# A change to a kernel

A Trainium2 kernel in Tile. Each change is traced through the code before it is run; then its result is given, and at the end why.

## The inputs

From the reference program:

~~~python
kernel_name = 'mk_flamingo_gated_d4_seqx_r8_c030b7'
~~~

The reference program's inputs, by name, type and shape:

~~~text
x: float32 [4, 256, 256]
ctx_512: float32 [4, 256, 64]
g_xattn: float32 [4]
g_ffn: float32 [4]
L0_xattn_W_k: float32 [64, 64]
L0_xattn_b_k: float32 [64]
L0_xattn_ln_gamma: float32 [256]
L0_xattn_ln_beta: float32 [256]
L0_ffn_gate_w: float32 [256, 8]
L0_ffn_gate_b: float32 [8]
L0_ffn_expert_w: float32 [8, 256, 256]
L0_ffn_expert_b: float32 [8, 256]
L1_xattn_Wq: float32 [256, 256]
L1_xattn_Wkv_expand: float32 [512, 64]
L1_xattn_Wout: float32 [256, 256]
L1_ffn_w_gate: float32 [1024, 256]
L1_ffn_w_up: float32 [1024, 256]
L1_ffn_w_down: float32 [256, 1024]
L2_xattn_Wq: float32 [64, 64]
L2_xattn_Wk: float32 [64, 64]
L2_xattn_gamma_raw: float32 []
L2_ffn_w12: float32 [8, 256, 256]
L2_ffn_w3: float32 [8, 256, 128]
L2_ffn_router_w: float32 [8, 256]
L2_ffn_expert_bias: float32 [8]
L2_ffn_sw1: float32 [1024, 256]
L2_ffn_sw2: float32 [1024, 256]
L2_ffn_sw3: float32 [256, 1024]
L3_ffn_W_router: float32 [8, 256]
L3_ffn_W_sgate: float32 [1, 256]
L3_ffn_Ws_gate_up: float32 [256, 1408]
L3_ffn_Ws_down: float32 [704, 256]
L3_ffn_We_gate_up: float32 [8, 256, 352]
L3_ffn_We_down: float32 [8, 176, 256]
~~~

## The kernel

This version passes the check below. Parts that the changes do not touch are left out, as marked.

~~~python
from contextlib import ExitStack, contextmanager
import numpy as np
import concourse.bass as bass
import concourse.tile as tile
from concourse import mybir
from concourse._compat import with_exitstack
from concourse.masks import make_identity
F32 = mybir.dt.float32
BF16 = mybir.dt.bfloat16
U32 = mybir.dt.uint32
AF = mybir.ActivationFunctionType
ALU = mybir.AluOpType
AX = mybir.AxisListType
PSUM = bass.MemoryType.PSUM
P = 128
B, S, D, C = 4, 256, 256, 64
NT = B * S // P
HT = NT // 2
TH = HT * P
KC = D // P
E = 8
H1, D1 = 16, 16
# ... lines 23 to 29 left out
ROUND = 12582912.0
NEG = -1.0e30
LOWEST = -3.0e38
# ... lines 33 to 37 left out
CW_END = CW_K2 + C
CHUNKS2S = [P] * (SH2 // P)
CHUNKS3S = [min(P, SH3 - c) for c in range(0, SH3, P)]
NB = (2 * B * S + E * (P - 1)) // P
@with_exitstack
def flamingo(ctx: ExitStack, tc: tile.TileContext, a: dict, out: bass.AP):
    nc = tc.nc
    const = ctx.enter_context(tc.tile_pool(name="const", bufs=1))
    wpool = ctx.enter_context(tc.tile_pool(name="wpool", bufs=11))
    xtp = ctx.enter_context(tc.tile_pool(name="xtp", bufs=2))
    xnp = ctx.enter_context(tc.tile_pool(name="xnp", bufs=10))
    tmp = ctx.enter_context(tc.tile_pool(name="tmp", bufs=4))
    small = ctx.enter_context(tc.tile_pool(name="small", bufs=4))
    pools = {}
    @contextmanager
    def psum(stage, singles, doubles):
        with ExitStack() as both:
            for n, bufs in ((1, singles), (2, doubles)):
                if bufs:
                    pools[n] = both.enter_context(
                        tc.tile_pool(name=f"ps{n}_{stage}", bufs=bufs, space=PSUM, reuse_waits="tile")
                    )
            yield
    def bank(dtype=F32):
        return pools[1].tile([P, 512 if dtype == F32 else 1024], dtype, tag="b1", name="b1")
    def banks():
        return pools[2].tile([P, 2, 512], F32, tag="b2", name="b2")
    stage = ctx.enter_context(ExitStack())
    stage.enter_context(psum("l0", 4, 2))
    def sm(shape, name, dtype=F32):
        return small.tile([P, *shape], dtype, tag=name, name=name)
    def t512(name):
        return tmp.tile([P, 512], F32, tag="t512", name=name)
    turn = [0]
    def evac(dst, src):
        turn[0] ^= 1
        if turn[0]:
            nc.vector.tensor_copy(dst, src)
        else:
            nc.scalar.copy(dst, src)
    def weights(src, width):
        w = wpool.tile([P, 1024], F32, tag="w", name="w")
        nc.sync.dma_start(w[:, :width], src)
        return w
    x = []
    xv = a["x"].rearrange("b (t p) d -> (b t) p d", p=P)
    for t in range(NT):
        xt = const.tile([P, D], F32, tag=f"x{t}", name=f"x{t}")
        nc.sync.dma_start(xt, xv[t])
        x.append(xt)
    ctxA = const.tile([C + 1, B * S], F32, tag="ctxA", name="ctxA")
    nc.sync.dma_start(ctxA, a["ctxA"])
    cw = const.tile([C + 1, CW_END], F32, tag="cw", name="cw")
    nc.sync.dma_start(cw, a["cw"])
    gates = const.tile([P, 2, 4], F32, tag="gates", name="gates")
    nc.sync.dma_start(gates[:, 0, :], a["g_xattn"].partition_broadcast(P))
    nc.sync.dma_start(gates[:, 1, :], a["g_ffn"].partition_broadcast(P))
    rows = const.tile([P, 2, D], F32, tag="rows", name="rows")
    nc.sync.dma_start(rows[:, 0, :], a["ln_gamma"].partition_broadcast(P))
    nc.sync.dma_start(rows[:, 1, :], a["ln_beta"].partition_broadcast(P))
    router = const.tile([P, KC, 3 * E + 1], F32, tag="router", name="router")
    nc.sync.dma_start(router, a["router"])
    rbias = const.tile([P, 2, E], F32, tag="rbias", name="rbias")
    nc.sync.dma_start(rbias[:, 0, :], a["gate_b"].partition_broadcast(P))
    nc.sync.dma_start(rbias[:, 1, :], a["expert_bias"].partition_broadcast(P))
    gam = const.tile([P, 1], F32, tag="gam", name="gam")
    nc.sync.dma_start(gam, a["gamma_raw"].partition_broadcast(P))
    had = const.tile([P, P], F32, tag="had", name="had")
    nc.sync.dma_start(had, a["hadamard"])
    ident = const.tile([P, P], F32, tag="ident", name="ident")
    make_identity(nc, ident)
    identb = const.tile([P, P], BF16, tag="identb", name="identb")
    nc.vector.tensor_copy(identb, ident)
    ones = const.tile([P, P], F32, tag="ones", name="ones")
    nc.gpsimd.memset(ones, 1.0)
    neghalf = const.tile([P, HT], F32, tag="neghalf", name="neghalf")
    nc.gpsimd.memset(neghalf, -0.5)
    iota = const.tile([P, E], F32, tag="iota", name="iota")
    nc.gpsimd.iota(iota, [[1, E]], base=0, channel_multiplier=0, allow_small_or_imprecise_dtypes=True)
    cmask = const.tile([P, 2, 3, P], BF16, tag="cmask", name="cmask")
# ... lines 118 to 127 left out
    zero = const.tile([P, D], F32, tag="zero", name="zero")
# ... lines 129 to 132 left out
    onesb = const.tile([P, P], BF16, tag="onesb", name="onesb")
    nc.gpsimd.memset(onesb, 1.0)
    before = const.tile([P, P], BF16, tag="before", name="before")
# ... lines 136 to 138 left out
    lower = const.tile([P, E, E], F32, tag="lower", name="lower")
# ... lines 140 to 144 left out
    block = const.tile([P, NB], F32, tag="block", name="block")
    nc.gpsimd.iota(block, [[1, NB]], base=0, channel_multiplier=0, allow_small_or_imprecise_dtypes=True)
    part = const.tile([P, 1], F32, tag="part", name="part")
    nc.gpsimd.iota(part, [[1, 1]], base=0, channel_multiplier=1, allow_small_or_imprecise_dtypes=True)
    def gate(kind, layer):
        return gates[:, kind, layer : layer + 1]
    def layernorm(h):
        mv = sm([HT, 2], "ln_mv")
        for i in range(HT):
            st = sm([6], "ln_st")
            nc.vector.bn_stats(st, x[h * HT + i])
            nc.vector.bn_aggr(mv[:, i, :], st)
        ve = sm([HT], "ln_ve")
        nc.vector.tensor_scalar_add(ve, mv[:, :, 1], 1e-5)
        rstd = sm([HT], "ln_rstd")
        nc.gpsimd.tensor_tensor(rstd, ve, neghalf, ALU.pow)
        tiles = []
        for i in range(HT):
            xn = xnp.tile([P, D], F32, tag="xn", name="xn")
            nc.vector.tensor_scalar(
                xn, x[h * HT + i], mv[:, i, 0:1], rstd[:, i : i + 1], ALU.subtract, ALU.mult
            )
            tiles.append(xn)
        return tiles
    def transposed(tiles):
        xt = xtp.tile([P, KC, TH], F32, tag="xnT", name="xnT")
        for kc in range(KC):
            pt = bank()
            for i, xn in enumerate(tiles):
                nc.tensor.transpose(pt[:, i * P : (i + 1) * P], xn[:, kc * P : (kc + 1) * P], ident)
            evac(xt[:, kc, :], pt)
        return xt
    def project(dst, lhs, rhs):
        for kc in range(KC):
            nc.tensor.matmul(dst, lhs(kc), rhs(kc), start=kc == 0, stop=kc == KC - 1)
    def route(xt, c0, n):
        pl = bank()[:, : HT * n].rearrange("p (t e) -> p t e", e=n)
        for i in range(HT):
            project(
                pl[:, i, :], lambda kc: xt[:, kc, i * P : (i + 1) * P], lambda kc: router[:, kc, c0 : c0 + n]
            )
        return pl
    def in_order():
        return tc.manual_schedule(engines={mybir.EngineType.PE})
    def top2(vals, hot):
        m8 = sm([HT, E], "top_m8")
        i8 = sm([HT, E], "top_i8", U32)
        for i in range(HT):
            nc.vector.max(out=m8[:, i, :], in_=vals[:, i, :])
            nc.vector.max_index(out=i8[:, i, :], in_max=m8[:, i, :], in_values=vals[:, i, :])
        at = sm([HT, 2], "top_at")
        nc.vector.tensor_copy(at, i8[:, :, 0:2])
        io = iota.unsqueeze(1).to_broadcast([P, HT, E])
        for n in range(2):
            nc.vector.tensor_tensor(hot[:, n], io, at[:, :, n : n + 1].to_broadcast([P, HT, E]), ALU.is_equal)
    class Dispatch:
        def __init__(self, name, pool, hot, combine):
            self.name, self.pool = name, pool
            mask = self.sm([NT + 1, E], "d_mask", BF16)
            nc.gpsimd.memset(mask[:, NT, :], 0.0)
            nc.vector.tensor_add(mask[:, :NT, :], hot[:, 0], hot[:, 1])
            pr = bank()[:, : (NT + 1) * E].rearrange("p (t e) -> p t e", e=E)
            for t in (NT, *range(NT)):
                r = (t + 1) % (NT + 1)
                nc.tensor.matmul(
                    pr[:, r:, :], onesb, mask[:, t : t + 1, :].to_broadcast([P, NT + 1 - r, E]),
                    start=t == NT, stop=False, skip_group_check=True,
                )
            nc.tensor.matmul(pr, before, mask, start=False, stop=True, skip_group_check=True)
            nb = self.sm([E], "d_nb")
            nc.vector.tensor_scalar(nb, pr[:, NT, :], 1.0 / P, 0.5 - 0.5 / P, ALU.mult, ALU.add)
            nc.vector.tensor_scalar_add(nb, nb, ROUND)
            nc.vector.tensor_scalar(nb, nb, ROUND, None, ALU.subtract)
            before_e = self.sm([E, E], "d_before")
            nc.vector.tensor_mul(before_e, lower, nb.unsqueeze(1).to_broadcast([P, E, E]))
            first = self.sm([E], "d_first")
            nc.vector.tensor_reduce(first, before_e, AX.X, ALU.add)
            end = self.sm([E], "d_end")
            nc.vector.tensor_add(end, first, nb)
            nc.vector.tensor_scalar_mul(first, first, float(P))
            place = self.sm([NT, E], "d_place")
            nc.vector.tensor_tensor(place, pr[:, :NT, :], first.unsqueeze(1).to_broadcast([P, NT, E]), ALU.add)
            pick = self.sm([2, NT, E], "d_pick")
            nc.vector.tensor_mul(pick, hot, place.unsqueeze(1).to_broadcast([P, 2, NT, E]))
            at = self.sm([2, NT], "d_at")
            nc.vector.tensor_reduce(at, pick, AX.X, ALU.add)
            self.at = self.sm([2, NT], "d_row", U32)
            nc.vector.tensor_copy(self.at, at)
            ended = self.sm([NB, E], "d_ended")
            nc.vector.tensor_tensor(
                ended, block.unsqueeze(2).to_broadcast([P, NB, E]), end.unsqueeze(1).to_broadcast([P, NB, E]),
                ALU.is_ge,
            )
            of = self.sm([NB], "d_expert")
            nc.vector.tensor_reduce(of, ended, AX.X, ALU.add)
            nc.vector.tensor_scalar(of, of, float(E - 1), float(P), ALU.min, ALU.mult)
            self.of = self.sm([NB], "d_of", U32)
            nc.vector.tensor_scalar(self.of, of, part, None, ALU.add)
            nc.vector.tensor_mul(pick, hot, combine.unsqueeze(1).to_broadcast([P, 2, NT, E]))
            self.coef = self.sm([2, NT], "d_coef")
            nc.vector.tensor_reduce(self.coef, pick, AX.X, ALU.add)
        def sm(self, shape, name, dtype=F32):
            return self.pool.tile([P, *shape], dtype, tag=name, name=name, bufs=1)
        def indices(self, ap):
            return bass.IndirectOffsetOnAxis(ap=ap, axis=0)
        def send(self, tiles):
            for t, xn in enumerate(tiles):
                for n in range(2):
                    sent = nc.gpsimd.indirect_dma_start(
                        out=rows_in, out_offset=self.indices(self.at[:, n, t : t + 1]), in_=xn, in_offset=None
                    )
                    if t + n:
                        tc.declare_no_dep(sent.ins, group=self.name, reason="all pairs have rows of their own")
                    tc.add_to_no_dep_group(self.name, sent.ins)
        def experts(self, src, ff, parts):
            hs = ff // parts
            state = {}
            def load(n):
                w = self.pool.tile([P, KC * 2 * ff + parts * D], F32, tag="d_w", name="d_w", bufs=6)
# ... lines 264 to 266 left out
                xb = self.pool.tile([P, D], F32, tag="d_x", name="d_x", bufs=6)
# ... lines 268 to 271 left out
                xbT = self.pool.tile([P, KC, P], F32, tag="d_xT", name="d_xT", bufs=3)
                evac(xbT.rearrange("p k t -> p (k t)"), pt)
                state[n] = w, xbT
            def up(n):
                w, xbT = state[n]
                pg = bank()[:, : 2 * ff]
                project(pg, lambda kc: xbT[:, kc, :], lambda kc: w[:, kc * 2 * ff : (kc + 1) * 2 * ff])
                hb = self.pool.tile([P, ff], F32, tag="d_h", name="d_h", bufs=3)
                nc.scalar.activation(hb, pg[:, :ff], AF.Silu)
                nc.vector.tensor_mul(hb, hb, pg[:, ff:])
                state[n] = w, hb
            def turn_round(n):
                w, hb = state[n]
                pt = bank()[:, : parts * P]
                for c in range(parts):
                    nc.tensor.transpose(pt[:hs, c * P : (c + 1) * P], hb[:, c * hs : (c + 1) * hs], ident)
                hbT = self.pool.tile([P, parts * P], F32, tag="d_hT", name="d_hT", bufs=3)
                evac(hbT[:hs], pt[:hs])
                state[n] = w, hbT
            def down(n):
                w, hbT = state.pop(n)
                po = bank()[:, :D]
                for c in range(parts):
                    c0 = KC * 2 * ff + c * D
                    nc.tensor.matmul(
                        po, hbT[:hs, c * P : (c + 1) * P], w[:hs, c0 : c0 + D], start=c == 0, stop=c == parts - 1
                    )
                y = self.pool.tile([P, D], F32, tag="d_y", name="d_y", bufs=4)
                evac(y, po)
                nc.sync.dma_start(rows_out[n * P : (n + 1) * P, :], y)
# ... lines 302 to 305 left out
        def collect(self):
            for t in range(NT):
                for n in range(2):
                    y = self.pool.tile([P, D], F32, tag="d_yt", name="d_yt", bufs=8)
                    nc.gpsimd.indirect_dma_start(
                        out=y, out_offset=None, in_=rows_out, in_offset=self.indices(self.at[:, n, t : t + 1])
                    )
                    add_scaled(t, y, self.coef[:, n, t : t + 1])
    def add_scaled(t, val, scale):
        nc.vector.scalar_tensor_tensor(x[t], val, scale, x[t], ALU.mult, ALU.add)
    def swiglu(dst, w, hs, xt):
        pg = banks()
        for side in range(2):
            project(
                pg[:hs, side, :],
                lambda kc: w[:, (side * KC + kc) * hs : (side * KC + kc + 1) * hs],
                lambda kc: xt[:, kc, :],
            )
        sil = t512("sil")
        nc.scalar.activation(sil[:hs, :], pg[:hs, 0, :], AF.Silu)
        nc.vector.tensor_mul(dst, pg[:hs, 1, :], sil[:hs, :])
    def shared_weights(name, sizes):
        return [(weights(a[name + "_s"][j, :, : 4 * hs + D], 4 * hs + D), hs) for j, hs in enumerate(sizes)]
    def shared_ffn(pool, ws, h, xt, scale):
        hT = pool.tile([P, len(ws), TH], F32, tag="hT", name="hT")
# ... lines 331 to 341 left out
    def moe_ffn(pool, name, sizes, router, scale, ff, parts, early):
        ws = shared_weights(name, sizes)
        hot = pool.tile([P, 2, NT, E], F32, tag="hot", name="hot", bufs=1)
        combine = pool.tile([P, NT, E], F32, tag="combine", name="combine", bufs=1)
# ... lines 346 to 367 left out
    with tc.tile_pool(name="l0a", bufs=1) as lp:
        kvT = lp.tile([C, B * S], F32, tag="kvT", name="kvT")
# ... lines 370 to 375 left out
        kvn = lp.tile([P, NT, C], F32, tag="kvn", name="kvn")
# ... lines 377 to 383 left out
        for h in range(2):
            xt = transposed(layernorm(h))
            sim = lp.tile([P, HT, S], F32, tag="sim", name="sim", bufs=2)
# ... lines 387 to 430 left out
    graph = const.tile([P, NT, S], F32, tag="graph", name="graph")
    def graph_rows(pool, qkT2, t, rows_of):
# ... lines 433 to 437 left out
        sim = pool.tile([P, S], F32, tag="g_sim", name="g_sim")
        sig = pool.tile([P, S], F32, tag="g_sig", name="g_sig")
        nc.vector.tensor_copy(sim, ps)
        nc.scalar.activation(sig, ps, AF.Sigmoid, scale=1.0 / 16.0)
        left = sim
        for k in range(0, TOPK2, 8):
            m8 = sm([8], "g_m8")
            nc.vector.max(out=m8, in_=left)
            if k + 8 < TOPK2:
                work = pool.tile([P, S], F32, tag="g_work", name="g_work")
# ... lines 448 to 453 left out
    def graph_batch(b, al):
        for it in range(2):
            pt = bank()[:, :S]
            for jt in range(2):
                nc.tensor.transpose(pt[:, jt * P : (jt + 1) * P], al[:, jt, it * P : (it + 1) * P], ident)
            nc.vector.tensor_add(graph[:, 2 * b + it, :], al[:, it, :], pt)
    with tc.tile_pool(name="l0f", bufs=2) as lp:
        eb = lp.tile([P, E * D], F32, tag="eb", name="eb", bufs=1)
        nc.sync.dma_start(eb, a["expert_b"].partition_broadcast(P))
        qkT2 = lp.tile([C, 2, B * S], F32, tag="qkT2", name="qkT2", bufs=1)
# ... lines 464 to 469 left out
        for h in range(2):
            xt = transposed(layernorm(h))
            pl = route(xt, 0, E)
            lg = sm([HT, E], "r_lg")
            nc.vector.tensor_add(lg, pl, rbias[:, 0:1, :].to_broadcast([P, HT, E]))
# ... lines 475 to 479 left out
            for i in range(HT):
                t = h * HT + i
                re = lp.tile([P, E, D], F32, tag="re", name="re")
                for j in range(E // 2):
                    pe = bank()
                    project(
                        pe, lambda kc: xt[:, kc, i * P : (i + 1) * P],
                        lambda kc: ws[j][:, kc * 2 * D : (kc + 1) * 2 * D],
                    )
                    be = t512("be0")
                    nc.vector.tensor_add(be, pe, eb[:, j * 2 * D : (j + 1) * 2 * D])
                    for e in (2 * j, 2 * j + 1):
                        nc.scalar.activation(
                            re[:, e, :], be[:, (e % 2) * D : (e % 2 + 1) * D], AF.Relu, scale=half[:, i, e : e + 1]
                        )
                for n in (4, 2, 1):
                    nc.gpsimd.tensor_add(re[:, :n, :], re[:, :n, :], re[:, n : 2 * n, :])
                add_scaled(t, re[:, 0, :], gate(1, 0))
                if t % 2 == 0:
                    al = lp.tile([P, 2, S], F32, tag="al", name="al")
# ... lines 500 to 502 left out
    with tc.tile_pool(name="l1", bufs=1) as l1:
        wq1 = [l1.tile([P, 2 * FF1], BF16, tag=f"wq1_{n}", name=f"wq1_{n}") for n in range(3)]
        mw = l1.tile([P, 3], F32, tag="mw", name="mw")
        rmw = l1.tile([P, 3], F32, tag="rmw", name="rmw")
        def ternary():
            part = sm([3, 2], "w_part")
            raw = [[weights(a[f"l1_w{n}"][j], FF1) for j in range(2)] for n in range(3)]
            for n in range(3):
                for j in range(2):
                    nc.vector.tensor_reduce(
                        part[:, n, j : j + 1], raw[n][j], AX.X, ALU.add, apply_absolute_value=True
                    )
            psum = bank()
            nc.tensor.matmul(psum[:, :6], ones, part.rearrange("p n j -> p (n j)"), start=True, stop=True)
            nc.vector.tensor_reduce(
                mw, psum[:, :6].rearrange("p (n j) -> p n j", j=2), AX.X, ALU.add
            )
            nc.vector.tensor_scalar(mw, mw, 1.0 / (FF1 * D), 1e-5, ALU.mult, ALU.max)
            nc.vector.reciprocal(rmw, mw)
            for n in range(3):
                for j in range(2):
                    w = raw[n][j]
                    nc.vector.tensor_scalar(w, w, rmw[:, n : n + 1], 1.0, ALU.mult, ALU.min)
                    nc.vector.tensor_scalar(w, w, -1.0, ROUND, ALU.max, ALU.add)
                    nc.vector.tensor_scalar(
                        wq1[n][:, j * FF1 : (j + 1) * FF1], w, ROUND, None, ALU.subtract
                    )
        stage.close()
        with tc.tile_pool(name="l1a", bufs=2) as lp, psum("l1a", 8, 0):
            wq = weights(a["l1_wq"], KC * 4 * P)
            wo = weights(a["l1_wo"], KC * D)
            kT = lp.tile([P, 4, B * S], F32, tag="kT1", name="kT1", bufs=1)
            for j in range(4):
                for h in range(2):
# ... lines 537 to 540 left out
                    )
                    evac(kT[:, j, h * TH : (h + 1) * TH], pk)
            vw = H1 * (D1 + 1)
            va = lp.tile([P, NT, H1, 32], F32, tag="va1", name="va1", bufs=1)
            nc.gpsimd.memset(va, 0.0)
            for t in range(NT):
                pk = bank()[:, :vw]
                nc.tensor.matmul(
                    pk, ctxA[:, t * P : (t + 1) * P], cw[:, CW_V1 : CW_V1 + vw], start=True, stop=True
                )
                evac(va[:, t, :, : D1 + 1], pk.rearrange("p (h d) -> p h d", d=D1 + 1))
            cms = []
            for n in range(2):
                cm = lp.tile([P, 2, 4, 4, 32], F32, tag=f"cm1_{n}", name=f"cm1_{n}", bufs=1)
                nc.gpsimd.memset(cm, 0.0)
                cms.append(cm)
            ternary()
            def group(n):
                return slice(32 * n, 32 * (n + 1))
            def masked(side):
                pn = [bank() for _ in range(4)]
                for n in range(4):
                    nc.tensor.matmul(
                        pn[n][:, : 3 * P].rearrange("p (a k) -> p a k", a=3)[:, 0::2, :], identb,
                        cmask[:, side, 0::2, :], start=True, stop=False,
                    )
                return pn
            def maxima(b):
                tok = slice((b % 2) * S, (b % 2 + 1) * S)
                qT = lp.tile([P, 4, S], F32, tag="qT1", name="qT1")
                for j in range(4):
                    pq = bank()[:, :S]
                    project(
                        pq, lambda kc: wq[:, kc * 512 + j * P : kc * 512 + (j + 1) * P], lambda kc: xt[:, kc, tok]
                    )
                    evac(qT[:, j, :], pq)
                m3 = lp.tile([P, 4, 4, 3], F32, tag="m31", name="m31")
                for j in range(4):
                    pn = masked(0)
                    for n in range(4):
                        nc.tensor.matmul(
                            pn[n][:, :P], qT[group(n), j, :P], kT[group(n), j, b * S : b * S + P],
                            start=False, stop=True,
                        )
                    for n in range(4):
                        nc.tensor.matmul(
                            pn[n][:, P : 3 * P], qT[group(n), j, P:], kT[group(n), j, b * S : (b + 1) * S],
                            start=False, stop=True, skip_group_check=True,
                        )
                    for n in range(4):
                        nc.vector.tensor_reduce(
                            m3[:, j, n, :], pn[n][:, : 3 * P].rearrange("p (a k) -> p a k", a=3), AX.X, ALU.max,
                            negate=True,
                        )
                    if j < 3:
                        yield None
                cm = cms[b % 2]
                nc.vector.tensor_copy(cm[:, 0, :, :, D1], m3[:, :, :, 0])
                nc.vector.tensor_tensor(cm[:, 1, :, :, D1], m3[:, :, :, 1], m3[:, :, :, 2], ALU.min)
                for qt in range(2):
                    pt = bank()
                    for j in range(4):
                        nc.tensor.transpose(
                            pt[:, j * P : (j + 1) * P], cm[:, qt, j].rearrange("p g c -> p (g c)"), ident
                        )
                    qv = qT[:, :, qt * P : (qt + 1) * P]
                    nc.vector.tensor_add(qv, qv, pt.rearrange("p (j q) -> p j q", j=4))
                yield qT
            def attended(b, qT):
                att = [lp.tile([P, H1, D1], F32, tag=f"att1_{qt}", name=f"att1_{qt}") for qt in range(2)]
                for j in range(4):
                    pn = masked(1)
                    for n in range(4):
                        nc.tensor.matmul(
                            pn[n][:, : 2 * P], kT[group(n), j, b * S : b * S + P], qT[group(n), j, :],
                            start=False, stop=True, skip_group_check=True,
                        )
                    for n in range(4):
                        nc.tensor.matmul(
                            pn[n][:, 2 * P : 3 * P], kT[group(n), j, b * S + P : (b + 1) * S], qT[group(n), j, P:],
                            start=False, stop=True,
                        )
                    pT = lp.tile([P, 4, 3 * P], F32, tag="pT1", name="pT1", bufs=3)
                    for n in range(4):
                        nc.scalar.activation(pT[:, n, :], pn[n][:, : 3 * P], AF.Exp, scale=0.25)
                    yield
                    if j % 2 == 0:
                        acc = bank().rearrange("p (j q) -> p j q", j=2)
                    for n in range(4):
                        nc.tensor.matmul(
                            acc[group(n), j % 2, :], va[:, 2 * b, 4 * j + n, :], pT[:, n, : 2 * P],
                            start=True, stop=False,
                        )
                    for n in range(4):
                        nc.tensor.matmul(
                            acc[group(n), j % 2, P:], va[:, 2 * b + 1, 4 * j + n, :], pT[:, n, 2 * P :],
                            start=False, stop=True,
                        )
                    if j % 2 == 0:
                        continue
                    oT = lp.tile([P, 2, S], F32, tag="oT1", name="oT1")
                    evac(oT, acc)
                    pt = bank()
                    for qt in range(2):
                        for jj in range(2):
                            c = (2 * qt + jj) * P
                            nc.tensor.transpose(pt[:, c : c + P], oT[:, jj, qt * P : (qt + 1) * P], ident)
                    ov = pt.rearrange("p (q h c) -> p q h c", q=2, h=8)
                    rec = sm([2, 8, 1], "a1_rec")
                    nc.vector.reciprocal(rec, ov[:, :, :, D1 : D1 + 1])
                    for qt in range(2):
                        nc.vector.tensor_mul(
                            att[qt][:, 4 * (j - 1) : 4 * (j + 1), :], ov[:, qt, :, :D1],
                            rec[:, qt].to_broadcast([P, 8, D1]),
                        )
                for qt in range(2):
                    attf = att[qt].rearrange("p h d -> p (h d)")
                    pt = bank()[:, :D]
                    for kc in range(KC):
                        nc.tensor.transpose(pt[:, kc * P : (kc + 1) * P], attf[:, kc * P : (kc + 1) * P], ident)
                    attT = lp.tile([P, D], F32, tag="attT1", name="attT1")
                    evac(attT, pt)
                    po = bank()[:, :D]
                    project(po, lambda kc: attT[:, kc * P : (kc + 1) * P], lambda kc: wo[:, kc * D : (kc + 1) * D])
                    add_scaled(2 * b + qt, po, gate(0, 1))
            behind = None
            for b in range(B + 1):
                if b < B and b % 2 == 0:
                    xt = transposed(layernorm(b // 2))
                ahead = maxima(b) if b < B else iter(())
                qT = None
                for _ in range(4):
                    qT = next(ahead, None)
                    if behind is not None:
                        next(behind)
                if behind is not None:
                    next(behind, None)
                behind = attended(b, qT) if b < B else None
        stage.enter_context(psum("l1f", 4, 2))
        with tc.tile_pool(name="l1f", bufs=2) as lp:
            gdn = l1.tile([P, 1], F32, tag="gdn", name="gdn")
            nc.vector.tensor_scalar(gdn, mw[:, 2:3], gate(1, 1), 1.0 / 128.0, ALU.mult, ALU.mult)
            def rounded(dst, src, scale, work):
                nc.vector.tensor_scalar(work, src, scale, ROUND, ALU.mult, ALU.add)
                nc.vector.tensor_scalar(dst, work, ROUND, 127.0, ALU.subtract, ALU.min)
            for h in range(2):
                tiles = layernorm(h)
                amax = sm([HT], "q_amax")
                for i in range(HT):
                    nc.vector.tensor_reduce(
                        amax[:, i : i + 1], tiles[i], AX.X, ALU.max, apply_absolute_value=True
                    )
                nc.vector.tensor_scalar_max(amax, amax, 1e-5)
# ... lines 694 to 700 left out
                for i in range(HT):
                    q = lp.tile([P, D], BF16, tag="xq", name="xq", bufs=4)
                    rounded(q, tiles[i], qs[:, i : i + 1], tiles[i])
                    xq.append(q)
                    diag = t512("diag")[:, :P]
                    nc.vector.tensor_scalar_mul(diag, ident, dq[:, i : i + 1])
                    nc.tensor.matmul(psb[:, i * P : (i + 1) * P], ones, diag, start=True, stop=True)
                sbc = t512("sbc")
                evac(sbc, psb)
                xqT = lp.tile([P, KC, TH], BF16, tag="xqT", name="xqT")
                for kc in range(KC):
                    pt = bank(BF16)
                    for i in range(HT):
                        nc.tensor.transpose(pt[:, i * P : (i + 1) * P], xq[i][:, kc * P : (kc + 1) * P], identb)
                    evac(xqT[:, kc, :], pt[:, :TH])
                z = lp.tile([P, FF1 // P, TH], F32, tag="z", name="z", bufs=3)
                for c in range(FF1 // P):
                    pg = banks()
                    for n in range(2):
                        project(
                            pg[:, n, :],
                            lambda kc: wq1[n][:, kc * FF1 + c * P : kc * FF1 + (c + 1) * P],
                            lambda kc: xqT[:, kc, :],
                        )
                    gs = t512("gs1")
                    nc.vector.tensor_mul(gs, pg[:, 0, :], sbc)
                    nc.scalar.activation(gs, gs, AF.Silu, scale=mw[:, 0:1])
                    nc.vector.tensor_mul(z[:, c, :], pg[:, 1, :], gs)
                for s in (1, 2, 4):
                    zn = lp.tile([P, FF1 // P, TH], F32, tag="z", name="z", bufs=3)
# ... lines 731 to 737 left out
                for i in range(HT):
# ... lines 739 to 744 left out
                    hm = sm([1], "q_hm")
                    nc.vector.tensor_reduce(hm, pf, AX.XY, ALU.max, apply_absolute_value=True)
                    nc.vector.tensor_scalar(hm, hm, cs[:, i : i + 1], 1e-5, ALU.mult, ALU.max)
                    hs = sm([1], "q_hs")
                    nc.vector.reciprocal(hs, hm)
                    nc.vector.tensor_scalar(hs, hs, cs[:, i : i + 1], 128.0, ALU.mult, ALU.mult)
                    work = lp.tile([P, FF1], F32, tag="hwork", name="hwork")
                    hq = lp.tile([P, FF1], BF16, tag="hq", name="hq")
# ... lines 753 to 756 left out
                    hqT = lp.tile([P, FF1], BF16, tag="hqT", name="hqT")
                    evac(hqT, pt)
                    po = bank()[:, :D]
                    for c in range(FF1 // P):
                        nc.tensor.matmul(
# ... lines 762 to 768 left out
    cg = const.tile([P, 2], F32, tag="cg", name="cg")
# ... lines 770 to 777 left out
    with tc.tile_pool(name="l2f", bufs=2) as lp:
        def router2(h, xt, hot, combine):
            nc.scalar.activation(combine, route(xt, E, E), AF.Sigmoid)
            sel = sm([HT, E], "r_lg")
            nc.vector.tensor_add(sel, combine, rbias[:, 1:2, :].to_broadcast([P, HT, E]))
            top2(sel, hot)
# ... lines 784 to 791 left out
    with tc.tile_pool(name="l3a", bufs=2) as lp, psum("l3a", 8, 0):
        kT = lp.tile([P, 2, B * S], F32, tag="kT3", name="kT3", bufs=1)
        nc.sync.dma_start(kT, a["l3_kT"])
        va = lp.tile([P, NT, KV3, 32], F32, tag="va3", name="va3", bufs=1)
        nc.sync.dma_start(va, a["l3_v"])
        pads = []
        for n in range(4):
            pad = lp.tile([P, 2, G3, 4, 32], F32, tag=f"pad3_{n}", name=f"pad3_{n}", bufs=1)
            nc.gpsimd.memset(pad, 0.0)
            pads.append(pad)
        def queries(qT, ah, qt, pad):
            pt = bank()
            for g in range(G3):
                nc.tensor.transpose(
                    pt[:, g * P : (g + 1) * P], pad[:, ah, g].rearrange("p k c -> p (k c)"), ident
                )
            evac(qT[:, ah, :, qt * P : (qt + 1) * P], pt.rearrange("p (g q) -> p g q", g=G3))
        def group(k):
            return slice(32 * k, 32 * (k + 1))
        class Maxima:
            def __init__(self, b):
                self.b = b
                self.units = [(ah, qt, g0) for ah in range(2) for qt in range(2) for g0 in (0, 2)]
                self.qT = lp.tile([P, 2, G3, S], F32, tag="qT3", name="qT3")
                self.qm = lp.tile([P, 2, G3, S], F32, tag="qm3", name="qm3")
                self.pads = pads[2 * (b % 2) : 2 * (b % 2) + 2]
                for qt, pad in enumerate(self.pads):
                    if b > 1:
                        nc.gpsimd.memset(pad[:, :, :, :, D3], 0.0)
                    for ah in range(2):
                        src = tiles[2 * (b % 2) + qt].rearrange("p (a k g d) -> p a g k d", a=2, k=4, g=G3)
                        nc.gpsimd.tensor_copy(pad[:, ah, :, :, :D3], src[:, ah])
                    for ah in range(2):
                        queries(self.qT, ah, qt, pad)
            def score(self, u, k, pn, half):
                ah, qt, g0 = self.units[u]
                nc.tensor.matmul(
                    pn[:, half * S : (half + 1) * S], self.qT[group(k), ah, g0 + half, qt * P : (qt + 1) * P],
                    kT[group(k), ah, self.b * S : (self.b + 1) * S], start=True, stop=True,
                )
            def reduce(self, u, k, pn):
                ah, qt, g0 = self.units[u]
                nc.vector.tensor_reduce(
                    self.pads[qt][:, ah, g0 : g0 + 2, k, D3], pn.rearrange("p (g s) -> p g s", g=2),
                    AX.X, ALU.max, negate=True,
                )
            def late(self, u):
                ah, qt, g0 = self.units[u]
                if g0:
                    queries(self.qm, ah, qt, self.pads[qt])
        class Sums:
            def __init__(self, b, qm):
                self.b, self.qm = b, qm
                self.units = [(ah, g0, kt) for ah in range(2) for g0 in (0, 2) for kt in range(2)]
                self.att = [lp.tile([P, H3, D3], F32, tag=f"att3_{qt}", name=f"att3_{qt}") for qt in range(2)]
                self.pT = {}
            def score(self, u, k, pn):
                ah, g0, kt = self.units[u]
                c = self.b * S + kt * P
                nc.tensor.matmul(
                    pn, kT[group(k), ah, c : c + P], self.qm[group(k), ah, g0 : g0 + 2, :], start=True, stop=True
                )
            def reduce(self, u, k, pn):
                if u not in self.pT:
                    self.pT[u] = lp.tile([P, 4, 2 * S], F32, tag="pT3", name="pT3", bufs=3)
                nc.scalar.activation(self.pT[u][:, k, :], pn, AF.Exp, scale=D3**-0.5)
            def sum(self, u):
                ah, g0, kt = self.units[u]
                if kt == 0:
                    self.acc = bank()
                pT = self.pT.pop(u)
                for k in range(4):
                    nc.tensor.matmul(
                        self.acc[group(k), :], va[:, 2 * self.b + kt, 4 * ah + k, :], pT[:, k, :],
                        start=kt == 0, stop=kt == 1,
                    )
                if kt:
                    self.oT = lp.tile([P, 2, S], F32, tag="oT3", name="oT3")
                    evac(self.oT.rearrange("p g q -> p (g q)"), self.acc)
            def late(self, u):
                ah, g0, kt = self.units[u]
                if kt == 0:
                    return
                pt = bank()
                for qt in range(2):
                    for g in range(2):
                        c = (2 * qt + g) * P
                        nc.tensor.transpose(pt[:, c : c + P], self.oT[:, g, qt * P : (qt + 1) * P], ident)
                ov = pt.rearrange("p (q g k c) -> p q k g c", q=2, g=2, k=4)
                rec = sm([2, 4, 2, 1], "a3_rec")
                nc.vector.reciprocal(rec, ov[:, :, :, :, D3 : D3 + 1])
                nc.vector.tensor_scalar_mul(rec, rec, gate(0, 3))
                for qt in range(2):
                    to = self.att[qt].rearrange("p (a k g) d -> p a k g d", a=2, k=4)[:, ah, :, g0 : g0 + 2, :]
                    nc.vector.tensor_mul(to, ov[:, qt, :, :, :D3], rec[:, qt].to_broadcast([P, 4, 2, D3]))
                if u == len(self.units) - 1:
                    for qt in range(2):
                        xt = x[2 * self.b + qt]
                        nc.gpsimd.tensor_add(xt, xt, self.att[qt].rearrange("p h d -> p (h d)"))
        def matmul_set(m, mk, s, sk, u):
            ms, ss = {k: bank() for k in mk}, {k: bank() for k in sk}
            for k in mk:
                m.score(u, k, ms[k], 0)
            for k in sk:
                s.score(u, k, ss[k])
            for k in mk:
                m.score(u, k, ms[k], 1)
            for k in mk:
                m.reduce(u, k, ms[k])
            for k in sk:
                s.reduce(u, k, ss[k])
# ... lines 903 to 935 left out
    with tc.tile_pool(name="l3f", bufs=2) as lp:
        sgate = lp.tile([P, NT], F32, tag="sgate", name="sgate", bufs=1)
        def router3(h, xt, hot, combine):
            pl = route(xt, 2 * E, E + 1)
            nmax = sm([HT], "r_max")
# ... lines 941 to 951 left out
        def scale3(h, i):
            return sgate[:, h * HT + i : h * HT + i + 1]
# ... lines 954 to 957 left out
def _kc(w):
    n = w.shape[1]
    return w.reshape(KC, P, n).transpose(1, 0, 2).reshape(P, KC * n)
def _chunks(up_gate, down, sizes):
    gate, up = up_gate
    out = np.zeros((len(sizes), P, 4 * max(sizes) + D), np.float32)
    c = 0
    for j, hs in enumerate(sizes):
        out[j, :, : 2 * hs] = _kc(gate[:, c : c + hs])
        out[j, :, 2 * hs : 4 * hs] = _kc(up[:, c : c + hs])
        out[j, :hs, 4 * hs : 4 * hs + D] = down[c : c + hs]
        c += hs
    return out
def _blocks(up, down):
    n = up.shape[2]
    out = np.zeros((E, P, KC * n + down.shape[1] * D), np.float32)
    out[:, :, : KC * n] = up.reshape(E, KC, P, n).transpose(0, 2, 1, 3).reshape(E, P, KC * n)
    out[:, : down.shape[2], KC * n :] = down.transpose(0, 2, 1, 3).reshape(E, down.shape[2], -1)
    return out.reshape(E * P, -1)
# ... lines 977 to 982 left out
    wkv, wq = i["L1_xattn_Wkv_expand"], i["L1_xattn_Wq"]
# ... lines 984 to 1004 left out
    va = np.zeros((B * S, KV3, 32), np.float32)
# ... lines 1006 to 1039 left out
def kernel(**inputs):
# ... lines 1041 to 1044 left out
    args = {
        n: nc.dram_tensor(f"in_{n}_dram", v.shape, mybir.dt.from_np(v.dtype), kind="ExternalInput").ap()
        for n, v in arrays.items()
    }
    out = nc.dram_tensor("out_dram", (B, S, D), F32, kind="ExternalOutput").ap()
# ... lines 1050 to 1054 left out
~~~

## The check

Each version is built for the chip and then run in the instruction-level simulator with its race detector on. The run must end, and the outputs must be finite and agree with the reference within bounds. A version can fail by a data race, a semaphore race, a deadlock, NaN or inf, wrong values, a read of memory that it has not written, or a refusal by the build. The simulator fills memory that was never written with NaN and refuses most reads of bytes that still belong to an earlier tile. Tile gives a tile its slot at its first write; tiles of one tag take their slots in the order in which the code first writes them, while other ready work may be reordered; a deadlock over slots is found when the kernel is built. The race detector takes semaphore waits and drains, with what follows from them, as order. Queue order serves between TensorE's matmuls and transposes, except in the row-tile case below; on another engine it does not order a compute instruction's write after an earlier compute instruction's read, whatever the distance. It also counts as data races, when nothing orders them, two engines on one PSUM bank and 32-partition quadrant, reads included; two matmuls from different row tiles of one tiling mode into one bank and quadrant; and two Pool instructions in which different Q7 cores both read or both write the same 16 partitions, the cores being counted from each operand's start partition. A wait on an engine's compute instruction covers its earlier compute instructions. Most reads of SBUF or PSUM bytes last written under another tensor's name are refused, padding included.

## Change 1, to the kernel above

~~~diff
--- before.py
+++ after.py
@@ -551,7 +551,7 @@
                 evac(va[:, t, :, : D1 + 1], pk.rearrange("p (h d) -> p h d", d=D1 + 1))
             cms = []
             for n in range(2):
-                cm = lp.tile([P, 2, 4, 4, 32], F32, tag=f"cm1_{n}", name=f"cm1_{n}", bufs=1)
+                cm = lp.tile([P, 2, 4, 32], F32, tag=f"cm1_{n}", name=f"cm1_{n}", bufs=1)
                 nc.gpsimd.memset(cm, 0.0)
                 cms.append(cm)
             ternary()
@@ -565,17 +565,20 @@
                         cmask[:, side, 0::2, :], start=True, stop=False,
                     )
                 return pn
-            def maxima(b):
-                tok = slice((b % 2) * S, (b % 2 + 1) * S)
-                qT = lp.tile([P, 4, S], F32, tag="qT1", name="qT1")
-                for j in range(4):
-                    pq = bank()[:, :S]
-                    project(
-                        pq, lambda kc: wq[:, kc * 512 + j * P : kc * 512 + (j + 1) * P], lambda kc: xt[:, kc, tok]
-                    )
-                    evac(qT[:, j, :], pq)
-                m3 = lp.tile([P, 4, 4, 3], F32, tag="m31", name="m31")
-                for j in range(4):
+            class Maxima:
+                def __init__(self, b, xt):
+                    self.b = b
+                    tok = slice((b % 2) * S, (b % 2 + 1) * S)
+                    self.qT = lp.tile([P, 4, S], F32, tag="qT1", name="qT1")
+                    for j in range(4):
+                        pq = bank()[:, :S]
+                        project(
+                            pq, lambda kc: wq[:, kc * 512 + j * P : kc * 512 + (j + 1) * P],
+                            lambda kc: xt[:, kc, tok],
+                        )
+                        evac(self.qT[:, j, :], pq)
+                def score(self, j):
+                    b, qT = self.b, self.qT
                     pn = masked(0)
                     for n in range(4):
                         nc.tensor.matmul(
@@ -587,28 +590,28 @@
                             pn[n][:, P : 3 * P], qT[group(n), j, P:], kT[group(n), j, b * S : (b + 1) * S],
                             start=False, stop=True, skip_group_check=True,
                         )
+                    m3 = lp.tile([P, 4, 3], F32, tag="m31", name="m31")
                     for n in range(4):
                         nc.vector.tensor_reduce(
-                            m3[:, j, n, :], pn[n][:, : 3 * P].rearrange("p (a k) -> p a k", a=3), AX.X, ALU.max,
+                            m3[:, n, :], pn[n][:, : 3 * P].rearrange("p (a k) -> p a k", a=3), AX.X, ALU.max,
                             negate=True,
                         )
-                    if j < 3:
-                        yield None
-                cm = cms[b % 2]
-                nc.vector.tensor_copy(cm[:, 0, :, :, D1], m3[:, :, :, 0])
-                nc.vector.tensor_tensor(cm[:, 1, :, :, D1], m3[:, :, :, 1], m3[:, :, :, 2], ALU.min)
-                for qt in range(2):
-                    pt = bank()
-                    for j in range(4):
+                    cm = cms[j % 2]
+                    nc.vector.tensor_copy(cm[:, 0, :, D1], m3[:, :, 0])
+                    nc.vector.tensor_tensor(cm[:, 1, :, D1], m3[:, :, 1], m3[:, :, 2], ALU.min)
+                def late(self, j):
+                    pt = bank()[:, :S]
+                    for qt in range(2):
                         nc.tensor.transpose(
-                            pt[:, j * P : (j + 1) * P], cm[:, qt, j].rearrange("p g c -> p (g c)"), ident
-                        )
-                    qv = qT[:, :, qt * P : (qt + 1) * P]
-                    nc.vector.tensor_add(qv, qv, pt.rearrange("p (j q) -> p j q", j=4))
-                yield qT
-            def attended(b, qT):
-                att = [lp.tile([P, H1, D1], F32, tag=f"att1_{qt}", name=f"att1_{qt}") for qt in range(2)]
-                for j in range(4):
+                            pt[:, qt * P : (qt + 1) * P], cms[j % 2][:, qt].rearrange("p g c -> p (g c)"), ident
+                        )
+                    nc.vector.tensor_add(self.qT[:, j, :], self.qT[:, j, :], pt)
+            class Sums:
+                def __init__(self, b, qT):
+                    self.b, self.qT = b, qT
+                    self.att = [lp.tile([P, H1, D1], F32, tag=f"att1_{qt}", name=f"att1_{qt}") for qt in range(2)]
+                def score(self, j):
+                    b, qT = self.b, self.qT
                     pn = masked(1)
                     for n in range(4):
                         nc.tensor.matmul(
@@ -620,62 +623,91 @@
                             pn[n][:, 2 * P : 3 * P], kT[group(n), j, b * S + P : (b + 1) * S], qT[group(n), j, P:],
                             start=False, stop=True,
                         )
-                    pT = lp.tile([P, 4, 3 * P], F32, tag="pT1", name="pT1", bufs=3)
+                    self.pT = lp.tile([P, 4, 3 * P], F32, tag="pT1", name="pT1", bufs=3)
                     for n in range(4):
-                        nc.scalar.activation(pT[:, n, :], pn[n][:, : 3 * P], AF.Exp, scale=0.25)
-                    yield
+                        nc.scalar.activation(self.pT[:, n, :], pn[n][:, : 3 * P], AF.Exp, scale=0.25)
+                    return self.pT
+                def sum(self, j, pT):
+                    b = self.b
                     if j % 2 == 0:
-                        acc = bank().rearrange("p (j q) -> p j q", j=2)
+                        self.acc = bank().rearrange("p (j q) -> p j q", j=2)
                     for n in range(4):
                         nc.tensor.matmul(
-                            acc[group(n), j % 2, :], va[:, 2 * b, 4 * j + n, :], pT[:, n, : 2 * P],
+                            self.acc[group(n), j % 2, :], va[:, 2 * b, 4 * j + n, :], pT[:, n, : 2 * P],
                             start=True, stop=False,
                         )
                     for n in range(4):
                         nc.tensor.matmul(
-                            acc[group(n), j % 2, P:], va[:, 2 * b + 1, 4 * j + n, :], pT[:, n, 2 * P :],
+                            self.acc[group(n), j % 2, P:], va[:, 2 * b + 1, 4 * j + n, :], pT[:, n, 2 * P :],
                             start=False, stop=True,
                         )
+                    if j % 2:
+                        self.oT = lp.tile([P, 2, S], F32, tag="oT1", name="oT1")
+                        evac(self.oT, self.acc)
+                def late(self, j):
                     if j % 2 == 0:
-                        continue
-                    oT = lp.tile([P, 2, S], F32, tag="oT1", name="oT1")
-                    evac(oT, acc)
+                        return
                     pt = bank()
                     for qt in range(2):
                         for jj in range(2):
                             c = (2 * qt + jj) * P
-                            nc.tensor.transpose(pt[:, c : c + P], oT[:, jj, qt * P : (qt + 1) * P], ident)
+                            nc.tensor.transpose(pt[:, c : c + P], self.oT[:, jj, qt * P : (qt + 1) * P], ident)
                     ov = pt.rearrange("p (q h c) -> p q h c", q=2, h=8)
                     rec = sm([2, 8, 1], "a1_rec")
                     nc.vector.reciprocal(rec, ov[:, :, :, D1 : D1 + 1])
                     for qt in range(2):
                         nc.vector.tensor_mul(
-                            att[qt][:, 4 * (j - 1) : 4 * (j + 1), :], ov[:, qt, :, :D1],
+                            self.att[qt][:, 4 * (j - 1) : 4 * (j + 1), :], ov[:, qt, :, :D1],
                             rec[:, qt].to_broadcast([P, 8, D1]),
                         )
-                for qt in range(2):
-                    attf = att[qt].rearrange("p h d -> p (h d)")
-                    pt = bank()[:, :D]
-                    for kc in range(KC):
-                        nc.tensor.transpose(pt[:, kc * P : (kc + 1) * P], attf[:, kc * P : (kc + 1) * P], ident)
-                    attT = lp.tile([P, D], F32, tag="attT1", name="attT1")
-                    evac(attT, pt)
-                    po = bank()[:, :D]
-                    project(po, lambda kc: attT[:, kc * P : (kc + 1) * P], lambda kc: wo[:, kc * D : (kc + 1) * D])
-                    add_scaled(2 * b + qt, po, gate(0, 1))
-            behind = None
-            for b in range(B + 1):
-                if b < B and b % 2 == 0:
-                    xt = transposed(layernorm(b // 2))
-                ahead = maxima(b) if b < B else iter(())
-                qT = None
-                for _ in range(4):
-                    qT = next(ahead, None)
-                    if behind is not None:
-                        next(behind)
-                if behind is not None:
-                    next(behind, None)
-                behind = attended(b, qT) if b < B else None
+                def turn(self):
+                    self.attT = []
+                    for qt in range(2):
+                        attf = self.att[qt].rearrange("p h d -> p (h d)")
+                        pt = bank()[:, :D]
+                        for kc in range(KC):
+                            nc.tensor.transpose(
+                                pt[:, kc * P : (kc + 1) * P], attf[:, kc * P : (kc + 1) * P], ident
+                            )
+                        attT = lp.tile([P, D], F32, tag="attT1", name="attT1")
+                        evac(attT, pt)
+                        self.attT.append(attT)
+                def output(self):
+                    for qt in range(2):
+                        attT = self.attT[qt]
+                        po = bank()[:, :D]
+                        project(
+                            po, lambda kc: attT[:, kc * P : (kc + 1) * P], lambda kc: wo[:, kc * D : (kc + 1) * D]
+                        )
+                        add_scaled(2 * self.b + qt, po, gate(0, 1))
+            with in_order():
+                steps = 4 * (B + 1)
+                plan = [([], []) for _ in range(steps + 5)]
+                xt = transposed(layernorm(0))
+                mx, sums, following = Maxima(0, xt), None, None
+                for n in range(steps + 5):
+                    b, j = divmod(n, 4)
+                    if j == 0 and 0 < n <= steps:
+                        sums = Sums(b - 1, mx.qT) if n < steps else None
+                        mx, following = following, None
+                    if mx is not None:
+                        mx.score(j)
+                        plan[n + 1][1].append(lambda m=mx, j=j: m.late(j))
+                    for todo in plan[n][0]:
+                        todo()
+                    if sums is not None:
+                        pT = sums.score(j)
+                        plan[n + 1][0].append(lambda s=sums, j=j, pT=pT: s.sum(j, pT))
+                        plan[n + 1][1].append(lambda s=sums, j=j: s.late(j))
+                        if j == 3:
+                            plan[n + 2][1].append(sums.turn)
+                            plan[n + 3][1].append(sums.output)
+                    for todo in plan[n][1]:
+                        todo()
+                    if j == 1 and b + 1 < B:
+                        if b % 2:
+                            xt = transposed(layernorm((b + 1) // 2))
+                        following = Maxima(b + 1, xt)
         stage.enter_context(psum("l1f", 4, 2))
         with tc.tile_pool(name="l1f", bufs=2) as lp:
             gdn = l1.tile([P, 1], F32, tag="gdn", name="gdn")
~~~

### Trace

1. Hunks in order.
 - `cm` goes from `[P, 2, 4, 4, 32]` to `[P, 2, 4, 32]`, still two tiles, `cms[0]` and `cms[1]`, each with `bufs=1`.
 - `maxima` becomes class `Maxima`: tag `qT1` and the `pq` banks in `__init__`, four `pn` banks in `score`, and `m31` now per `j` as `[P, 4, 3]`.
 - `late(j)` transposes `cms[j % 2]` into one bank and adds it to `self.qT[:, j, :]`.
 - `attended` becomes `Sums`, with `score`, `sum`, `late`, `turn` and `output`; tags `pT1`, `acc` (b1), `oT1`, `att1_*`, `attT1`.
 - The generator loop becomes a 25-step loop under `in_order()`, with `plan` lists and a `following` object built at `j == 1`.

2. Indices of the loop. `steps = 20`, so `plan` has 25 entries, 0 to 24.
 - n=0 scores `Maxima(0)`, j=0. n=1 creates `Maxima(1)`. n=4 sets `sums = Sums(0, ...)` and `mx = Maxima(1)`.
 - n=5 (b=1, `b % 2` true) makes a new `xt` and `Maxima(2)`. n=9 creates `Maxima(3)`; n=13 creates none.
 - n=16 sets `Sums(3)` and `mx = None`. n=20 sets `sums = None`.
 - The furthest append is `plan[22]` at n=19, inside the list. The default arguments `m=mx`, `j=j`, `s=sums`, `pT=pT` bind at creation. Closed.

3. The new `cm` shapes. `cm[:, 0, :, D1]` is [128, 4], as is `m3[:, :, 0]`. `cms[j % 2][:, qt]` flattens to 4*32 = 128 columns, so the transpose output is [128, 128] at `qt * P`, and the sum into `self.qT[:, j, :]` is [128, 256] on both sides. Columns other than `D1` keep the zero from `nc.gpsimd.memset(cm, 0.0)`. VectorE reads one PSUM operand there, which the Trainium skill's PSUM page allows. Legal.

4. Is `cms[j % 2]` overwritten before `late(j)` reads it? `late(j)` is traced at step n+1 after `score(j+1)`, which writes the other tile; `score(j+2)` writes this one at n+2, later in code, and Tile orders that write after the read. The order of j across b keeps alternating (3 then 0). Values hold.

5. Does `Sums.score(j)` see the maxima? For b=0, `late(0)` is traced at n=1 and `late(3)` at n=4 in `plan[4][1]`. `Sums(0).score(0)` at n=4 reads only slice 0, and `score(3)` comes at n=7. The reads follow their writes.

6. How many `qT1` tiles live at once? `lp` is opened with `bufs=2`, and `self.qT = lp.tile([P, 4, S], F32, tag="qT1", name="qT1")` gives no `bufs` of its own, so there are two slots.
 - qT(0) is first written at n=0, qT(1) at n=1. Both slots are taken.
 - qT(2) is first written by `evac(self.qT[:, j, :], pq)` in `Maxima(2)`, created at n=5.
 - The last reader of qT(0) is `Sums(0).score(3)`, traced at n=7. The release of a tile depends on all its accessors, so qT(2) gets no slot before the matmuls of n=7 finish.
 In the old loop `maxima(b)` was advanced only alongside `attended(b - 1)`, so two tiles sufficed. Now construction runs three steps ahead, and a third is wanted.

7. Is that merely a delay? The projections of `Maxima(2)` need no `qT1` slot, so TensorE can run them; each writes a `pq = bank()[:, :S]`. The four evacuations all target qT(2) and all wait, so four b1 banks stay occupied until n=7's scores are done. The pool is `psum("l1a", 8, 0)`: eight b1 banks.

8. Other banks held as n=6 starts. `sum(0)` ran at n=5 from `plan[5][0]` and took `self.acc = bank()...`. That bank is released only after `evac(self.oT, self.acc)` in `sum(1)`, in `plan[6][0]`. The code of n=6 traces `mx.score(j)` before `plan[6][0]`. Held: 4 `pq` + 1 `acc` = 5, leaving 3.

9. `Maxima(1).score(2)` at n=6 calls `masked(0)`, which does `pn = [bank() for _ in range(4)]` and writes all four with the mask matmuls before any product of q and k. Three get a bank; the fourth waits.
 - The first three cannot be released: their later matmuls and `tensor_reduce` follow the fourth mask matmul in the TensorE order that `in_order()` keeps with `tc.manual_schedule(engines={mybir.EngineType.PE})`.
 - `acc` cannot be released: `sum(1)` lies behind the same matmul.
 - The `pq` banks cannot be released: their evacuations want qT(0)'s slot, which needs n=7.
 Nine banks are wanted of eight, and the waits form a cycle.

10. Could reordering of TensorE break the cycle? Suppose `sum(1)` ran early and freed the first `acc`. Then four banks remain beside `pq`, and n=6 gets through. At n=7, `sum(2)` takes a new `acc` (`plan[7][0]`) before `Sums(0).score(3)` asks for four more. b1 tiles are first written in code order, so `acc` comes first; 4 + 1 + 4 = 9 again, and `acc` needs `sum(3)`, which needs that very score's `pT`. The cycle closes here as well, so it does not depend on how strict the manual order is.

11. Do earlier steps escape? At n=1 `Maxima(1)` finds the second `qT1` slot free, so its four `pq` banks drain. At n=5 `transposed(layernorm(1))` uses banks evacuated to `xnT`, whose second slot of two is enough. The first trip into trouble is n=5 to n=6.

12. Remaining places, briefly. `attT1` is written twice per `turn` with two slots and read in `output` one step later; the next `turn` is four steps on. `pT1` has three slots, each read one step after it is written. `oT1` is read by `late` in the same step as its evacuation. `att1_*` have two slots each. None adds a fault.

13. Weighing. The certain fault is the slot cycle: qT(2) waits for qT(0), whose last reads lie behind matmuls that need banks held by qT(2)'s own unevacuated projections. It involves no data value and should be met when the schedule is built, before any simulation. The forecast is a deadlock over slots.

Verdict before the run: it deadlocks (chance of passing: 3 in 100).

### Result

The version deadlocked.

~~~text
DeadlockException: Deadlock detected!
Tile w_6005 (needed by I-6006, InstDMACopy from kernel.py::80) is waiting for a slot of tag 'w' (without tag= or offset=, a tile's tag is its name) of pool 'wpool' (bufs=11); all of that tag's slots are held by w_1218, w_1220, w_3283, w_3285, w_3287, w_3289, w_3291, w_3293, w_3295, w_3297, w_6003.
Tile qT1_1642 (needed by I-1646, InstTensorCopy from kernel.py::77) is waiting for a slot of tag 'qT1' (without tag= or offset=, a tile's tag is its name) of pool 'l1a' (bufs=2); all of that tag's slots are held by qT1_1359, qT1_1426.
Tile b1_1662 (needed by I-1666, InstMatmult from kernel.py::563) is waiting for a slot of tag 'b1' (without tag= or offset=, a tile's tag is its name) of pool 'ps1_l1a' (bufs=8); all of that tag's slots are held by b1_1570, b1_1643, b1_1647, b1_1651, b1_1655, b1_1659, b1_1660, b1_1661.
If the tiles on a line above must be live at the same time, raise bufs= for their tag or give some of them another tag.
  line 1082, in kernel: with tile.TileContext(nc) as tc:
~~~

## Trying a fix

Steps 6 to 9 found it: `qT1_1642` is `Maxima(2)`'s, held out by `qT1_1359` and `qT1_1426`. `b1_1570` is `acc`, `b1_1643` to `b1_1655` the four `pq` banks, `b1_1659` to `b1_1661` three mask banks, and `b1_1662` the fourth. A third `qT1` slot is needed.

~~~diff
--- before.py
+++ after.py
@@ -570,5 +570,5 @@
                     self.b = b
                     tok = slice((b % 2) * S, (b % 2 + 1) * S)
-                    self.qT = lp.tile([P, 4, S], F32, tag="qT1", name="qT1")
+                    self.qT = lp.tile([P, 4, S], F32, tag="qT1", name="qT1", bufs=3)
                     for j in range(4):
                         pq = bank()[:, :S]
~~~

With three slots `Maxima(2)` evacuates its four `pq` banks at once. `Maxima(3)`, built at n=9, takes the slot last read at n=7, so three suffice. The slot adds 4 KiB per partition, while the two smaller `cm` tiles return 6 KiB. In TensorE order the score banks drain through VectorE or ScalarE, leaving `acc` harmless. A fault in the new order that the deadlock hid is the remaining risk, and a small one. Chance of passing: 90 in 100.

The patched version passed the check.

The pass confirms that a third `qT1` slot closes the deadlock and that neither values nor the race check hid a second fault. It does not show behaviour on a chip, where the patched version was not run. The patch cures the fault, adds no order and keeps the whole change. It gives up only 4 KiB per partition for the slot. The printed lines show no other tag to mend.

## Why change 1 failed

The rule, from the stated slot behaviour: tiles of one tag that are live at the same time need that many slots. A matmul kept in order then waits for good if the bank it needs returns only through matmuls behind it. Before the change, `maxima(b)` was advanced only beside `attended(b - 1)`, so two `qT1` slots sufficed.

On a chip. The build stops while the instructions are being ordered, so no program exists and nothing reaches a chip.

The trace in hindsight. Steps 6 to 9 decided it, and the result bears them out; the pass with `bufs=3` on `qT1` alone confirms the missing slot.

Step 10 is moot: it supposes that `sum(1)` runs early, which the TensorE order of `in_order()` excludes. Its last claim, that the cycle does not depend on how strict the manual order is, is unsupported: were ready matmuls free to pass the waiting one, the first `pn` banks could take their score matmuls, be read and be released.

Step 6 is slightly off in placing the first write of qT(0) at n=0: `Maxima(0, xt)` writes it before the loop, which changes nothing. The trace did not foresee the waiting `w_6005`, likely later weight loading held up behind the stall. Step 12's finding that the other tags add no fault agrees with the pass of the patched version.

To carry over. When a change builds a pipeline object earlier than its predecessor is retired, count the tiles of each tag alive at that step against `bufs`, then add the PSUM banks whose evacuation waits on that slot to the banks that the engine kept in order wants next.
